# A change to a kernel

A Trainium2 kernel in Tile for eight cores. Each change is traced through the code before it is run; then its result is given, and at the end why.

## The inputs

From the reference program:

~~~python
kernel_name = 'mk_xattn_ffn_d2_seqx_r4_b1f57e'
~~~

The reference program's inputs, by name, type and shape, before any split over the cores:

~~~text
x: bfloat16 [16, 128, 256]
ctx_1024: bfloat16 [16, 128, 256]
L0_xattn_Wq: bfloat16 [256, 256]
L0_xattn_Wkv: bfloat16 [256, 512]
L0_xattn_Wout: bfloat16 [256, 256]
L0_ffn_clip_x: bfloat16 [1]
L0_ffn_clip_down: bfloat16 [1]
L0_ffn_w_gate: bfloat16 [704, 256]
L0_ffn_w_up: bfloat16 [704, 256]
L0_ffn_w_down: bfloat16 [256, 704]
L1_xattn_igate_kernel: bfloat16 [768, 4]
L1_xattn_igate_bias: bfloat16 [4]
L1_xattn_fgate_kernel: bfloat16 [768, 4]
L1_xattn_fgate_bias: bfloat16 [4]
L1_xattn_rms_scale: bfloat16 [64]
L1_ffn_gate_w: bfloat16 [256, 8]
L1_ffn_w1: bfloat16 [8, 256, 1024]
L1_ffn_w3: bfloat16 [8, 256, 1024]
L1_ffn_w2: bfloat16 [8, 1024, 256]
~~~

## The kernel

This version passes the check below. Parts that the changes do not touch are left out, as marked.

~~~python
from contextlib import ExitStack
from concourse import bass, mybir
import concourse.tile as tile
from concourse.dve_ops import TENSOR_MUL_SAT
from concourse.kernels.custom_comms.operand import DstId, remote_transfer
from concourse.libnrt import TRN2_NUM_CORES_PER_NODE, PhysicalAddress, get_dma_mask_from_physical, logical_to_physical_core_id
F32 = mybir.dt.float32
BF = mybir.dt.bfloat16
F16 = mybir.dt.float16
I32 = mybir.dt.int32
U32 = mybir.dt.uint32
ACT = mybir.ActivationFunctionType
ALU = mybir.AluOpType
AX = mybir.AxisListType
P = 128
# ... lines 16 to 29 left out
def _body(tc, nc, ins, outs, st):
    V, S, G, T, SY = nc.vector, nc.scalar, nc.gpsimd, nc.tensor, nc.sync
    big = st.enter_context(tc.sbuf_pool(name="big", bufs=1))
    kp = st.enter_context(tc.sbuf_pool(name="kp", bufs=1))
    sm = st.enter_context(tc.sbuf_pool(name="sm", bufs=1))
    front = ExitStack()
    con = front.enter_context(tc.sbuf_pool(name="con", bufs=1))
    wk = front.enter_context(tc.sbuf_pool(name="wk", bufs=2))
    x_d, c_d = ins["x"], ins["ctx_1024"]
    out = outs[0]
    slots = {}
    consts = {}
    def const(en, v):
        if (en, v) not in consts:
            r = en.alloc_register(f"c{v}")
            en.reg_mov(r, v)
            consts[en, v] = r
        return consts[en, v]
    S.preload_act_table_set("natural_log_exp_and_others")
# ... lines 49 to 51 left out
    S.dma_start(out=cx[:], in_=c_d.rearrange("b p d -> p b d"))
# ... lines 53 to 68 left out
    SY.dma_start(out=clip[:, 0:1], in_=ins["L0_ffn_clip_x"][:].unsqueeze(0).to_broadcast([P, 1]))
    SY.dma_start(out=clip[:, 1:2], in_=ins["L0_ffn_clip_down"][:].unsqueeze(0).to_broadcast([P, 1]))
# ... lines 71 to 74 left out
    for i, nm in enumerate(("L1_xattn_igate_bias", "L1_xattn_fgate_bias")):
        for b in range(2):
            SY.dma_start(out=gb[4 * b : 4 * b + 4, i : i + 1], in_=ins[nm][:].unsqueeze(1))
    rms = con.tile([P, 64], BF, name="rms")
    SY.dma_start(out=rms[:], in_=ins["L1_xattn_rms_scale"][:].unsqueeze(0).to_broadcast([P, 64]))
    gw = con.tile([P, 2, 8], BF, name="gw")
    SY.dma_start(out=gw[:], in_=ins["L1_ffn_gate_w"].rearrange("(k p) e -> p k e", p=P))
    moe_w = []
    for e in range(8):
        moe_w.append((
# ... lines 85 to 89 left out
    for e in range(8):
        moe_q.append((moe_w[e][0], ins["L1_ffn_w1"][e].rearrange("(k p) f -> p k f", p=P)))
        moe_q.append((moe_w[e][1], ins["L1_ffn_w3"][e].rearrange("(k p) f -> p k f", p=P)))
        moe_q.append((moe_w[e][2], ins["L1_ffn_w2"][e].rearrange("(c p) d -> p c d", p=P)))
    last = [None]
    def moe_load(n, after=None):
        for _ in range(min(n, len(moe_q))):
            t, src = moe_q.pop(0)
            d = SY.dma_start(out=t[:], in_=src)
            if after is not None:
                tc.add_manual_dep(d.ins, after.ins.name, mybir.DependencyInfo(mybir.DependencyClass.Sync, mybir.DependencyReason.DATA), reason="pace")
                after = None
            elif last[0] is not None:
# ... lines 103 to 105 left out
    zer = kp.tile([P, 512], BF, name="zer")
    V.memset(zer[:], 0.0)
    idb = kp.tile([P, P], BF, name="idb")
    G.memset(idb[:], 0.0)
    G.affine_select(out=idb[:], in_=idb[:], pattern=[[-1, P]], compare_op=ALU.not_equal, fill=1.0, base=0, channel_multiplier=1)
    idh = con.tile([P, P], F16, name="idh")
    G.tensor_copy(idh[:], idb[:])
# ... lines 113 to 116 left out
        G.affine_select(out=evn[r, 0:1], in_=evn[r, 0:1], pattern=[[0, 1]], compare_op=ALU.is_ge, fill=0.0, base=15, channel_multiplier=-1)
        G.affine_select(out=evn[r, 1:2], in_=evn[r, 1:2], pattern=[[0, 1]], compare_op=ALU.is_ge, fill=0.0, base=-16, channel_multiplier=1)
    oh32 = con.tile([P, 8], BF, name="oh32")
    G.memset(oh32[:], 0.0)
    for q in range(4):
        r = slice(32 * q, 32 * q + 32)
        G.affine_select(out=oh32[r], in_=oh32[r], pattern=[[1, 8]], compare_op=ALU.not_equal, fill=1.0, base=0, channel_multiplier=-1)
    vau = con.tile([P, 2, 16, 17], F16, name="vau")
    G.memset(vau[:, :, :, 16:17], 1.0)
    mneg = []
    for q in range(4):
        t = con.tile([P, 2, 32], BF, name=f"mneg{q}")
        G.memset(t[:], 0.0)
        mneg.append(t)
    ones = con.tile([P, P], BF, name="ones")
    V.memset(ones[:], 1.0)
    onef = con.tile([P, P], F32, name="onef")
    V.memset(onef[:], 1.0)
    noh = con.tile([40, 8], BF, name="noh")
    G.tensor_scalar(out=noh[:], in0=oh32[0:40], scalar1=-1.0, scalar2=None, op0=ALU.mult)
    M2 = con.tile([40, P], BF, name="M2")
    G.memset(M2[:], 0.0)
    A2 = con.tile([40, P], BF, name="A2")
    G.memset(A2[:], 0.0)
    tri = con.tile([P, P], BF, name="tri")
    G.affine_select(out=tri[:], in_=ones[:], pattern=[[1, P]], compare_op=ALU.is_gt, fill=0.0, base=0, channel_multiplier=-1)
    neg = con.tile([P, 4, P], BF, name="neg")
    G.affine_select(out=neg[:], in_=zer[:].rearrange("p (a b) -> p a b", a=4), pattern=[[0, 4], [1, P]], compare_op=ALU.is_ge, fill=-1e30, base=0, channel_multiplier=-1)
    ioti = con.tile([P, 256], I32, name="ioti")
    G.iota(ioti[:], pattern=[[1, 256]], base=0, channel_multiplier=0)
    iob = kp.tile([P, 256], BF, name="iob")
    G.tensor_copy(iob[:], ioti[:])
    io8 = con.tile([P, 8], F32, name="io8")
# ... lines 150 to 157 stand in the diff
        G.memset(t[64:128, 5:6], 1.0)
        wm.append(t)
    ln_t = {}
    def ln_bn(xin, b, tag):
        if tag not in ln_t:
            ln_t[tag] = (sm.tile([P, 2, 6], F32, name=f"st6{tag}"), sm.tile([P, 2, 2], F32, name=f"mv{tag}"), sm.tile([P, 2, 1], F32, name=f"lv{tag}"), sm.tile([P, 2, 1], F32, name=f"rs{tag}"))
        V.bn_stats(ln_t[tag][0][:, b], xin(b))
    def ln_ag(b, tag):
        V.bn_aggr(ln_t[tag][1][:, b], ln_t[tag][0][:, b])
    def ln_stats(xin, b, tag):
        ln_bn(xin, b, tag)
        ln_ag(b, tag)
    def ln_eps(bs, tag):
        st6, mv, lv, rs = ln_t[tag]
        V.tensor_scalar(out=lv[:, bs], in0=mv[:, bs, 1:2], scalar1=1e-5, scalar2=None, op0=ALU.add)
    def ln_rstd(bs, tag):
        st6, mv, lv, rs = ln_t[tag]
        S.activation(lv[:, bs], lv[:, bs], ACT.Ln)
        S.activation(rs[:, bs], lv[:, bs], ACT.Exp, scale=-0.5)
    def ln_apply(xin, dst, b, tag):
        st6, mv, lv, rs = ln_t[tag]
        V.tensor_scalar(out=dst[:, b], in0=xin(b), scalar1=mv[:, b, 0:1], scalar2=rs[:, b], op0=ALU.subtract, op1=ALU.mult)
    wT, sws, ivs, q16s = [], [], [], []
    for i in range(2):
        wT.append(con.tile([P, 2, 704], BF, name=f"wT{i}"))
        sws.append(sm.tile([P, 6], F32, name=f"sw{i}"))
        ivs.append(sm.tile([P, 6], F32, name=f"iv{i}"))
        q16s.append(con.tile([P, 6, 256], F16, name=f"q16{i}", tag=f"q16{i}"))
    dmx = sm.tile([P, 2], F32, name="dmx")
    dsc = sm.tile([P, 2], F32, name="dsc")
    div = sm.tile([P, 2], F32, name="div")
    d16 = con.tile([P, 2, 704], F16, name="d16", tag="d16")
    wdT = con.tile([P, 6, 256], BF, name="wdT")
    def w_reduce(i, part):
        lo, hi, n_p = ((0, 2, P), (2, 4, P), (4, 5, P), (5, 6, 64))[part]
        V.tensor_reduce(out=wm[i][:n_p, lo:hi], in_=wnat[i][:n_p, lo:hi], axis=AX.X, op=ALU.max, apply_absolute_value=True)
    def w_scale(i):
        V.tensor_scalar(out=sws[i][:], in0=wm[i][:], scalar1=1.0 / 127.0, scalar2=None, op0=ALU.mult)
        V.reciprocal(ivs[i][:], sws[i][:])
        for c in range(6):
            n_p = P if c < 5 else 64
            G.tensor_scalar(out=q16s[i][:n_p, c], in0=wnat[i][:n_p, c], scalar1=ivs[i][:n_p, c : c + 1], scalar2=R16, op0=ALU.mult, op1=ALU.add)
    def w_int(i):
        V.tensor_scalar(out=wnat[i][:, 0:5], in0=q16s[i][:, 0:5], scalar1=R16, scalar2=127.0, op0=ALU.subtract, op1=ALU.min)
        V.tensor_scalar(out=wnat[i][0:64, 5], in0=q16s[i][0:64, 5], scalar1=R16, scalar2=127.0, op0=ALU.subtract, op1=ALU.min)
    def d_reduce(k):
        V.tensor_reduce(out=dmx[:, k : k + 1], in_=wdn[:, k], axis=AX.X, op=ALU.max, apply_absolute_value=True)
    def d_scale():
        V.tensor_scalar(out=dsc[:], in0=dmx[:], scalar1=1.0 / 127.0, scalar2=None, op0=ALU.mult)
        V.reciprocal(div[:], dsc[:])
        for k in range(2):
            G.tensor_scalar(out=d16[:, k], in0=wdn[:, k], scalar1=div[:, k : k + 1], scalar2=R16, op0=ALU.mult, op1=ALU.add)
    def d_int():
        for k in range(2):
            V.tensor_scalar(out=wdn[:, k], in0=d16[:, k], scalar1=R16, scalar2=dsc[:, k : k + 1], op0=ALU.subtract, op1=ALU.mult)
    EN = mybir.EngineType
    cur = [None]
    def small(shape, dt, name):
        return cur[0].tile(shape, dt, name=name, tag="sml", bufs=2)
    def one(shape, dt, name):
        return cur[0].tile(shape, dt, name=name, tag="one", bufs=5)
# ... lines 219 to 224 left out
    def transposed(src, idt, dt, name, engines, by="k", alloc=one, out_dt=None):
        dst = [con.tile([P, 2, P], out_dt or dt, name=f"{name}{h}") for h in range(2)]
        for h in range(2):
            pt = alloc([P, 2, P], dt, f"p{name}{h}")
            for g in range(2):
                k, b = (h, g) if by == "k" else (g, h)
                T.transpose(pt[:, g], src[:, b, k * P : k * P + P], idt[:])
            engines[h](dst[h][:], pt[:])
# ... lines 233 to 235 left out
    def w_transpose(i, k):
        pt = one([P, 704], BF, "ptw")
        for c in range(6):
            n_p = P if c < 5 else 64
            T.transpose(pt[:, c * P : c * P + n_p], wnat[i][:n_p, c, k * P : k * P + P], idb[:n_p, :n_p])
        S.activation(wT[i][:, k], pt[:], ACT.Identity)
    def d_transpose(g):
        pt = one([P, 3, 256], BF, "ptd")
        for c3 in range(3):
            c = 3 * g + c3
            n_p = P if c < 5 else 64
            for k in range(2):
                T.transpose(pt[:n_p, c3, k * P : k * P + P], wdn[:, k, c * P : c * P + n_p], idb[:])
        if g == 0:
            S.activation(wdT[:, 0:3], pt[:], ACT.Identity)
        else:
            S.activation(wdT[:, 3:5], pt[:, 0:2], ACT.Identity)
            S.activation(wdT[0:64, 5], pt[0:64, 2], ACT.Identity)
    dum[0] = st.enter_context(tc.psum_pool(name="psD", bufs=1)).tile([P, 512], F32, name="dum")
    psA = ExitStack()
    cur[0] = psA.enter_context(tc.psum_pool(name="psA", bufs=1))
    ordered = ExitStack()
    ordered.enter_context(tc.manual_schedule(engines={EN.PE, EN.DVE, EN.Activation}))
    if True:
        for en, vals in ((T, (1, 2, 128)), (V, (1, 2, 128, 256)), (S, (1, 2, 128, 256))):
            for v in vals:
                const(en, v)
        warm(5)
        xb = lambda b: x[:, b]
        xn = con.tile([P, 2, 256], F16, name="xn")
# ... lines 266 to 268 left out
        cxT = transposed(cx, idb, BF, "cxT", (act_copy, V.tensor_copy))
        ln_rstd(slice(0, 2), "a")
        warm(2)
        kT = [con.tile([P, 2, 256], F16, name=f"kT{par}") for par in range(2)]
# ... lines 273 to 275 left out
        for t in range(2):
# ... lines 277 to 280 left out
            if t == 0:
                for par in range(2):
                    S.activation(kT[par][:, t], pk[:], ACT.Copy, scale=evn[:, par : par + 1])
        xnT = transposed(xn, idh, F16, "xnT", (V.tensor_copy, act_copy))
        for par in range(2):
            V.tensor_scalar(out=kT[par][:, 1], in0=pks[1][:], scalar1=evn[:, par : par + 1], scalar2=None, op0=ALU.mult)
        qT = [con.tile([P, 256], F16, name=f"qT{t}") for t in range(2)]
# ... lines 288 to 292 left out
        def v_proj(b):
            pv = small([P, 256], F32, "pv")
# ... lines 295 to 300 left out
        def s_unit(b, g):
# ... lines 302 to 307 left out
            V.tensor_reduce(out=mneg[2 * b + g // 2][:, g % 2, 0:4], in_=ps_s[:], axis=AX.X, op=ALU.max, negate=True)
        def m_unit(b, u, cp):
            pm = small([P, P], BF, "pm")
            r2 = slice(64 * u, 64 * u + 64)
            T.transpose(pm[r2, :], mneg[2 * b + u][:].rearrange("p a c -> p (a c)"), idb[:])
            mT = wk.tile([P, P], BF, name="mT")
            cp(mT[r2, :], pm[r2, :])
            return mT
        class Unit:
            def __init__(self, b, g):
                self.b, self.r = slice(b * P, b * P + P), slice(32 * g, 32 * g + 32)
                self.ps = one([P, 4, P], F32, "ps_t")
                self.at = wk.tile([P, 4, P], F16, name="at", bufs=4)
            def score(self, c):
                t, par = c // 2, c % 2
                T.matmul(self.ps[:, c], lhsT=kT[par][self.r, t, self.b], rhs=qT[t][self.r, self.b], start=(c == 0), stop=False, skip_group_check=True)
            def shift(self, c, mT):
                T.matmul(self.ps[:, c], lhsT=oh32[self.r, c : c + 1].to_broadcast([32, P]), rhs=mT[self.r, :], start=False, stop=(c == 3), skip_group_check=True)
            def exp(self):
                S.activation(self.at[:], self.ps[:], ACT.Exp, scale=0.25)
# ... lines 328 to 335 left out
        def av_unit(b, g, at):
            if g == 0:
                po_t[b] = small([P, 16, 17], F32, "po")
# ... lines 339 to 341 left out
        def o_norm(b):
            po = po_t[b]
            rc = sm.tile([P, 16, 1], F32, name=f"rc{b}")
            V.reciprocal(rc[:], po[:, :, 16:17])
            ob = wk.tile([P, 16, 16], F16, name="ob")
            V.tensor_tensor(out=ob[:], in0=po[:, :, 0:16], in1=rc[:].to_broadcast([P, 16, 16]), op=ALU.mult)
            return ob
        def o_T(b, ob, cp):
            pt = small([P, 2, P], F16, "pto")
            oT = con.tile([P, 2, P], F16, name=f"oT{b}")
            for k in range(2):
                T.transpose(pt[:, k], ob[:].rearrange("p h d -> p (h d)")[:, k * P : k * P + P], idh[:])
            cp(oT[:], pt[:])
            return oT
        def o_proj(b, oT):
            pw = small([P, 256], F32, "pw")
            for k in range(2):
                T.matmul(pw[:], lhsT=oT[:, k], rhs=wo[:, k], start=(k == 0), stop=(k == 1))
            V.tensor_tensor(out=x1[b][:], in0=x[:, b], in1=pw[:], op=ALU.add)
# ... lines 361 to 363 left out
        def extremes(b):
            V.tensor_reduce(out=ext[:, b, 0:1], in_=x1[b][:], axis=AX.X, op=ALU.max)
            V.tensor_reduce(out=ext[:, b, 1:2], in_=x1[b][:], axis=AX.X, op=ALU.min)
# ... lines 367 to 437 left out
        V.tensor_scalar(out=ext[:, 1], in0=ext[:, 1], scalar1=mvb[:, 1, 0:1], scalar2=rsb[:, 1], op0=ALU.subtract, op1=ALU.mult)
        V.tensor_reduce(out=ext[:, 0, 0:1], in_=h0[:, 0], axis=AX.X, op=ALU.max, apply_absolute_value=True)
        hm1 = sm.tile([P, 1], F32, name="hm01")
        V.tensor_reduce(out=hm1[:], in_=ext[:].rearrange("p a b -> p (a b)")[:, 0:4], axis=AX.X, op=ALU.max, apply_absolute_value=True)
# ... lines 442 to 457 left out
        pr0 = small([1, P], F32, "pr")
        T.transpose(pr0[:], hm1[:], idf[:])
        lm0 = sm.tile([1, 1], F32, name="lm0")
        V.tensor_reduce(out=lm0[:], in_=pr0[:], axis=AX.X, op=ALU.max)
        gcx = sm.tile([40, P], F32, name="gcx")
        S.activation(gcx[:], pgx[:], ACT.Identity, bias=gbf[:])
        tc.keep_in_program_order(S.preload_act_table_set("silu_and_others"))
        V.tensor_scalar(out=sg[:], in0=sg[:], scalar1=1.0, scalar2=None, op0=ALU.add)
        V.reciprocal(sg[:], sg[:])
        for which in range(2):
            G.tensor_scalar(out=sgr[:, which], in0=onef[0:1, :], scalar1=sg[0:1, which : which + 1], scalar2=1.0 / 127.0, op0=ALU.mult, op1=ALU.mult)
# ... lines 469 to 477 left out
        def exchange(lm, which):
# ... lines 479 to 483 left out
            pg = small([P, 8], F32, "pg")
            T.matmul(pg[:], lhsT=sgr[:, which], rhs=gm[:], start=True, stop=True)
            s = sm.tile([P, 1], F32, name=f"s{which}")
            r = V.tensor_reduce(out=s[:], in_=pg[:], axis=AX.X, op=ALU.max)
# ... lines 488 to 492 left out
        xq = wk.tile([P, 2, 256], F16, name="xq16")
        sgu = sm.tile([P, 2, 6], F32, name="sgu")
        warm(3)
        V.tensor_scalar(out=xq[:], in0=h0[:], scalar1=ix[:], scalar2=R16, op0=ALU.mult, op1=ALU.add)
        V.tensor_scalar(out=xq[:], in0=xq[:], scalar1=R16 - 128.0, scalar2=R16 + 127.0, op0=ALU.max, op1=ALU.min)
        xqT = transposed(
            xq, idh, F16, "xqT",
            (lambda o, i: V.tensor_scalar(out=o, in0=i, scalar1=R16, scalar2=None, op0=ALU.subtract), lambda o, i: S.activation(o, i, ACT.Copy, bias=-R16)),
            out_dt=BF,
        )
        for i in range(2):
            V.tensor_scalar(out=sgu[:, i], in0=sws[i][:], scalar1=sx[:], scalar2=None, op0=ALU.mult)
# ... lines 505 to 507 left out
        for c in range(6):
            n_p = P if c < 5 else 64
            pgu = one([P, 2, 256], F32, "pgu")
            ga = wk.tile([P, 256], F32, name="ga")
            for i in range(2):
                for k in range(2):
                    T.matmul(pgu[:n_p, i], lhsT=wT[i][:, k, c * P : c * P + n_p], rhs=flat(xqT[k]), start=(k == 0), stop=(k == 1))
            S.activation(ga[:n_p], pgu[:n_p, 0], ACT.Silu, scale=sgu[:n_p, 0, c : c + 1])
            V.tensor_tensor(out=hh[:n_p, c], in0=ga[:n_p], in1=pgu[:n_p, 1], op=ALU.mult)
            if c != 1:
                q = max(c - 1, 0)
                V.tensor_reduce(out=hmc[:, q : q + 1], in_=hh[:, q], axis=AX.X, op=ALU.max, apply_absolute_value=True)
        V.tensor_reduce(out=hmc[:64, 5:6], in_=hh[:64, 5], axis=AX.X, op=ALU.max, apply_absolute_value=True)
        hm2 = sm.tile([P, 1], F32, name="hm2")
        V.tensor_tensor_reduce(out=hmc[:], in0=hmc[:], in1=sgu[:, 1], scale=1.0, scalar=0.0, op0=ALU.mult, op1=ALU.max, accum_out=hm2[:])
        warm(3)
        pr1 = small([1, P], F32, "pr")
        T.transpose(pr1[:], hm2[:], idf[:])
        lm1 = sm.tile([1, 1], F32, name="lm1")
        V.tensor_reduce(out=lm1[:], in_=pr1[:], axis=AX.X, op=ALU.max)
        d_int()
        warm(1)
        d_transpose(0)
        d_transpose(1)
        warm(4)
        rm1 = con.tile([P, 64], F32, name="rm1")
        G.tensor_scalar(out=rm1[:], in0=rms[:], scalar1=1.0, scalar2=None, op0=ALU.add)
        cau = con.tile([P, 2, 4, P], F16, name="cau")
        cxh = cx[:].rearrange("p b (h d) -> p b h d", d=64)
        G.tensor_copy(cau[:, :, :, 0:64], cxh)
        for b in range(2):
# ... lines 539 to 546 stand in the diff
        for k in range(2):
            T.matmul(pgs[:], lhsT=oneh[:].to_broadcast([P, P]), rhs=gw[:, k], start=(k == 0), stop=(k == 1))
        ngs = sm.tile([P, 8], F32, name="ngs")
        S.activation(ngs[:], pgs[:], ACT.Copy, scale=-1.0)
        sh, ih = exchange(lm1, 1)
        hA = con.tile([P, 3, 256], F16, name="hA", tag="q160")
        hB = con.tile([P, 3, 256], F16, name="hB", tag="d16")
        hq = con.tile([P, 6, 256], BF, name="hq", tag="q161")
        shu = sm.tile([P, 6], F32, name="shu")
        x2 = [con.tile([P, 256], F32, name=f"x2{b}") for b in range(2)]
        x2b = lambda b: x2[b][:]
        V.tensor_scalar(out=shu[:], in0=sgu[:, 1], scalar1=ih[:], scalar2=None, op0=ALU.mult)
        warm(6)
        for c in range(3):
            S.activation(hA[:, c], hh[:, c], ACT.Copy, scale=shu[:, c : c + 1], bias=R16)
        tc.keep_in_program_order(S.preload_act_table_set("natural_log_exp_and_others"))
        for c in range(3, 6):
            n_p = P if c < 5 else 64
            V.tensor_scalar(out=hB[:n_p, c - 3], in0=hh[:n_p, c], scalar1=shu[:n_p, c : c + 1], scalar2=R16, op0=ALU.mult, op1=ALU.add)
        cuts = ((hB[:, 0:2], hq[:, 3:5]), (hB[0:64, 2], hq[0:64, 5]))
        for t, o in cuts:
            V.tensor_scalar(out=t, in0=t, scalar1=R16 - 128.0, scalar2=R16 + 127.0, op0=ALU.max, op1=ALU.min)
        for t, o in cuts:
            V.tensor_scalar(out=o, in0=t, scalar1=R16, scalar2=None, op0=ALU.subtract)
        V.tensor_scalar(out=hA[:], in0=hA[:], scalar1=R16 - 128.0, scalar2=R16 + 127.0, op0=ALU.max, op1=ALU.min)
        V.tensor_scalar(out=hq[:, 0:3], in0=hA[:], scalar1=R16, scalar2=None, op0=ALU.subtract)
        pd = [one([P, 256], F32, "pd") for b in range(2)]
        for b, half in ((0, (3, 4, 5)), (1, (3, 4, 5)), (0, (0, 1, 2)), (1, (0, 1, 2))):
            for c in half:
                n_p = P if c < 5 else 64
                T.matmul(pd[b][:], lhsT=hq[:n_p, c, b * P : b * P + P], rhs=wdT[:n_p, c], start=(c == 3), stop=(c == 2))
# ... lines 578 to 584 left out
        qn = con.tile([P, 2, 256], F16, name="qn")
        for b in range(2):
            V.scalar_tensor_tensor(out=x2[b][:], in0=pd[b][:], scalar=sh[:], in1=x1[b][:], op0=ALU.mult, op1=ALU.add)
# ... lines 588 to 590 left out
        pgt = small([40, P], F32, "pgt")
        T.matmul(pgt[:], lhsT=idf[0:40, 0:40], rhs=gcx[:], start=True, stop=False)
        pD = [one([P, 4, P], F32, f"pD{b}") for b in range(2)]
        for b in range(2):
            T.matmul(pD[b][:], lhsT=idb[:], rhs=neg[:], start=True, stop=False, skip_group_check=True)
        qnT = [con.tile([P, 2, P], F16, name=f"qnT{b}") for b in range(2)]
        warm(4)
        for b in range(2):
            pt = small([P, 2, P], F16, "pqn") if b == 0 else one([P, 2, P], F16, "pqn")
            for k in range(2):
                T.transpose(pt[:, k], qn[:, b, k * P : k * P + P], idh[:])
            (V.tensor_copy if b == 0 else act_copy)(qnT[b][:], pt[:])
# ... lines 603 to 617 left out
        V.tensor_scalar(out=lf[:], in0=pgt[0:8], scalar1=0.0, scalar2=None, op0=ALU.min)
# ... lines 619 to 621 left out
        V.tensor_tensor(out=lf[:], in0=lf[:], in1=ab[:], op=ALU.subtract)
        Cc = sm.tile([8, P], F32, name="Cc")
        V.tensor_tensor_scan(out=Cc[:], data0=one8[:], data1=lf[:], initial=0.0, op0=ALU.mult, op1=ALU.add)
        aa = sm.tile([8, P], F32, name="aa")
        V.tensor_tensor(out=aa[:], in0=ig[:], in1=Cc[:], op=ALU.subtract)
        MM = sm.tile([8, P], F32, name="MM")
        V.tensor_tensor_scan(out=MM[:], data0=aa[:], data1=aa[:], initial=-3e38, op0=ALU.max, op1=ALU.max)
        G.tensor_copy(A2[0:8, :], aa[:])
        G.tensor_tensor(out=A2[32:40, :], in0=aa[:], in1=A2[0:8, :], op=ALU.subtract)
        warm(9)
        V.tensor_copy(M2[0:8, :], MM[:])
        V.tensor_tensor(out=M2[32:40, :], in0=MM[:], in1=M2[0:8, :], op=ALU.subtract)
        mt = sm.tile([8, P], F32, name="mt")
        V.tensor_tensor(out=mt[:], in0=Cc[:], in1=MM[:], op=ALU.add)
# ... lines 636 to 638 left out
        V.scalar_tensor_tensor(out=nmc[:], in0=mvc[:, :, 0:1], scalar=-1.0, in1=rsc[:], op0=ALU.mult, op1=ALU.mult)
# ... lines 640 to 642 left out
        for t, by in ((ngr, rsc), (ngm, nmc)):
            for b in range(2):
                G.tensor_scalar(out=t[:, b], in0=ngs[:], scalar1=by[:, b], scalar2=None, op0=ALU.mult)
        dT = [con.tile([P, 4, P], F32, name=f"dT{b}") for b in range(2)]
        for b in range(2):
            T.matmul(pD[b][:], lhsT=A2[:], rhs=oh32[0:40, 4 * b : 4 * b + 4].unsqueeze(2).to_broadcast([40, 4, P]), start=False, stop=False, skip_group_check=True)
            for h in range(4):
                bh = 4 * b + h
                T.matmul(pD[b][:, h], lhsT=noh[:, bh : bh + 1].to_broadcast([40, P]), rhs=M2[:], start=False, stop=(h == 3), skip_group_check=True)
            S.activation(dT[b][:], pD[b][:], ACT.Exp)
        pT = small([P, 8], F32, "pT")
# ... lines 654 to 657 left out
        cT = [[con.tile([P, 2, P], F16, name=f"cT{b}{par}") for par in range(2)] for b in range(2)]
        pc = [one([P, 4, P], F32, f"pc{b}") for b in range(2)]
        pnn = [small([P, 4], F32, "pnn") for b in range(2)]
        x3 = [kp.tile([P, 256], F32, name=f"x3{b}") for b in range(2)]
        x3b = lambda b: x3[b][:]
        sq = [wk.tile([P, 4, 64], F32, name=f"sq{b}", bufs=1) for b in range(2)]
        tt = [wk.tile([P, 4, 64], F32, name=f"tt{b}", bufs=1) for b in range(2)]
# ... lines 665 to 668 left out
        for b in range(2):
            for par in range(2):
                V.scalar_tensor_tensor(out=cT[b][par][:], in0=pS[par][:, b], scalar=0.125, in1=dT[b][:].rearrange("p (k r) t -> p k r t", r=2)[:, :, par], op0=ALU.mult, op1=ALU.mult)
# ... lines 672 to 677 left out
        V.tensor_scalar(out=em[:], in0=em[:], scalar1=1e-6, scalar2=None, op0=ALU.add)
        for b in range(2):
            V.scalar_tensor_tensor(out=nn[:, b], in0=pnn[b][:], scalar=1e-6, in1=em[:, b], op0=ALU.add, op1=ALU.max)
            V.tensor_reduce(out=ms[b][:], in_=sq[b][:], axis=AX.X, op=ALU.add)
            V.scalar_tensor_tensor(out=n2[:, b], in0=nn[:, b], scalar=64e-6, in1=nn[:, b], op0=ALU.mult, op1=ALU.mult)
            V.tensor_tensor(out=ms[b][:], in0=ms[b][:], in1=n2[:, b], op=ALU.add)
            S.activation(ms[b][:], ms[b][:], ACT.Ln, scale=1.0 / 64.0)
            S.activation(cf[b][:], ms[b][:], ACT.Exp, scale=-0.5)
        def x3_mul(b):
            V.tensor_tensor(out=tt[b][:], in0=pc[b][:, :, 64:128], in1=cf[b][:].unsqueeze(2).to_broadcast([P, 4, 64]), op=ALU.mult)
        warm(10)
        xs = con.tile([P, 2, 256], F16, name="xs")
        yT = [con.tile([P, 2, P], F16, name=f"yT{b}") for b in range(2)]
        pl = [None, None]
        for b in range(2):
            x3_mul(b)
            V.tensor_tensor(out=x3[b][:], in0=tt[b][:].rearrange("p h d -> p (h d)"), in1=x2[b][:], op=ALU.add)
            S.activation(xs[:, b], x3[b][:], ACT.Identity, scale=rsc[:, b], bias=nmc[:, b])
        ln_bn(x3b, 0, "d")
        for b in range(2):
            pt = one([P, 2, P], F16, f"pyT{b}")
            for k in range(2):
                T.transpose(pt[:, k], xs[:, b, k * P : k * P + P], idh[:])
            (V.tensor_copy if b == 0 else act_copy)(yT[b][:], pt[:])
# ... lines 702 to 710 left out
        ix8 = sm.tile([P, 2, 8], U32, name="ix8")
        V.tensor_tensor(out=zb[:, 0], in0=ngm[:, 0], in1=pl[0][:], op=ALU.add)
        ln_ag(1, "d")
        V.scalar_tensor_tensor(out=z[:, 0], in0=ngr[:, 0], scalar=mvd[:, 0, 0:1], in1=zb[:, 0], op0=ALU.mult, op1=ALU.add)
        ln_eps(slice(0, 2), "d")
        ln_rstd(slice(0, 2), "d")
        V.max(out=mx8[:, 0], in_=z[:, 0])
        V.max_index(out=ix8[:, 0], in_max=mx8[:, 0], in_values=z[:, 0])
        V.tensor_tensor(out=zb[:, 1], in0=ngm[:, 1], in1=pl[1][:], op=ALU.add)
        V.scalar_tensor_tensor(out=z[:, 1], in0=ngr[:, 1], scalar=mvd[:, 1, 0:1], in1=zb[:, 1], op0=ALU.mult, op1=ALU.add)
        V.max(out=mx8[:, 1], in_=z[:, 1])
        V.max_index(out=ix8[:, 1], in_max=mx8[:, 1], in_values=z[:, 1])
        nmr = sm.tile([P, 2, 1], F32, name="nmr")
        rr = sm.tile([P, 2, 1], F32, name="rr")
        G.tensor_scalar(out=nmr[:], in0=mvd[:, :, 0:1], scalar1=-1.0, scalar2=None, op0=ALU.mult)
        G.tensor_tensor(out=nmr[:], in0=nmr[:], in1=rsd[:], op=ALU.mult)
        G.tensor_tensor(out=rr[:], in0=rsd[:], in1=isc[:], op=ALU.mult)
        y = kp.tile([P, 2, 256], F16, name="y")
        for b in range(2):
            S.activation(y[:, b], x3[b][:], ACT.Identity, scale=rsd[:, b], bias=nmr[:, b])
        ixf = sm.tile([P, 2, 2], F32, name="ixf")
        V.tensor_copy(ixf[:], ix8[:, :, 0:2])
        oh = sm.tile([P, 2, 2, 8], F32, name="oh")
        V.tensor_tensor(out=oh[:], in0=io8[:].unsqueeze(1).unsqueeze(1).to_broadcast([P, 2, 2, 8]), in1=ixf[:].unsqueeze(3).to_broadcast([P, 2, 2, 8]), op=ALU.is_equal)
        mk = sm.tile([P, 2, 8], BF, name="mk")
        V.tensor_tensor(out=mk[:], in0=oh[:, :, 0], in1=oh[:, :, 1], op=ALU.add)
        dl = sm.tile([P, 2, 1], F32, name="dl")
        V.tensor_tensor(out=dl[:], in0=mx8[:, :, 1:2], in1=mx8[:, :, 0:1], op=ALU.subtract)
        V.tensor_tensor(out=dl[:], in0=dl[:], in1=rr[:], op=ALU.mult)
        S.activation(dl[:], dl[:], ACT.Exp)
# ... lines 741 to 754 stand in the diff
        T.matmul(pp[:, 1], lhsT=ones[:], rhs=mk[:, 0], start=False, stop=True)
        T.matmul(dum[0][:, 256:512], lhsT=idf[:], rhs=x3[1][:], start=False, stop=False, skip_group_check=True)
# ... lines 757 to 785 stand in the diff
    ps = st.enter_context(tc.psum_pool(name="ps2", bufs=1))
    if True:
        acc = dum[0][:].rearrange("p (b d) -> p b d", b=2)
        lastsel = [None]
        def select(e, en=G):
            Se = kp.tile([P, 2, 256], BF, name="Se", bufs=4)
            for b in range(2):
                lastsel[0] = en.tensor_scalar(out=Se[:, b], in0=iob[:], scalar1=pos[:, b, e : e + 1], scalar2=None, op0=ALU.is_equal)
            return Se
        def gather(e, Se):
            pg = ps.tile([P, 2, 256], F32, name="pg", tag="g", bufs=1)
            for k in range(2):
                for b in range(2):
                    T.matmul(pg[:, k].shape_from_register(rt["n"][e]), lhsT=y[:, b, k * P : k * P + P], rhs=Se[:, b].shape_from_register(rt["n"][e]), start=(b == 0), stop=(b == 1))
            return pg
        def gathered(e, pg):
            yg = kp.tile([P, 2, 256], BF, name="yg", bufs=2)
            V.tensor_copy(yg[:].shape_from_register(rv["n"][e]), pg[:].shape_from_register(rv["n"][e]))
            return yg
        def turn(e, Se):
            pt = ps.tile([P, 512], F32, name="pst", bufs=1)
            pb = pt[:, 0:256].bitcast(BF).rearrange("p (s b t) -> p s b t", s=2, b=2)
            for sb in range(2):
                for b in range(2):
                    T.matmul(pt[:, 256 + sb : 257 + sb], lhsT=Se[:, b, sb * P : sb * P + P], rhs=wh[:, b, e : e + 1], start=(b == 0), stop=(b == 1))
# ... lines 811 to 823 stand in the diff
            pa = [ps.tile([P, 2, 256], F32, name=f"pa{i}", bufs=2) for i in range(2)]
            for i in range(2):
                for ch in range(2):
                    c = 2 * cp + ch
                    for k in range(2):
                        T.matmul(pa[i][:, ch].shape_from_register(rt["n"][e]), lhsT=moe_w[e][i][:, k, c * P : c * P + P], rhs=yg[:, k].shape_from_register(rt["n"][e]), start=(k == 0), stop=(k == 1))
            sl = wk.tile([P, 2, 256], BF, name="sl")
            S.activation(sl[:].shape_from_register(ra["n"][e]), pa[0][:].shape_from_register(ra["n"][e]), ACT.Silu)
            V.custom_op(
                TENSOR_MUL_SAT,
                out=hT[:, 2 * cp : 2 * cp + 2, 0:255].shape_from_register(rv["n"][e]),
                in0=pa[1][:, :, 0:255].shape_from_register(rv["n"][e]),
                in1=sl[:, :, 0:255].shape_from_register(rv["n"][e]),
                s0=3.38e38,
                s1=-3.38e38,
            )
        def down(e, hT):
            po = ps.tile([P, 2, 256], F32, name="po2", tag="g", bufs=1)
            for d in range(2):
                for c in range(8):
# ... lines 844 to 889 stand in the diff
            if 0 < e < 5:
                Ses[e + 3] = select(e + 3)
            if e == 4:
                for t in (every, hT7):
                    d = G.memset(t[:], 0.0)
                    tc.add_manual_dep(d.ins, lastsel[0].ins.name, mybir.DependencyInfo(mybir.DependencyClass.NoSync, mybir.DependencyReason.DATA), reason="order")
            if 0 < e < 7:
# ... lines 897 to 923 stand in the diff
    with tc.collective(replica_groups=RG, shared_outs=[every[:]], sems=7) as cc:
        for arm in tc.SwitchCoreId([mybir.EngineType.Pool, mybir.EngineType.SP, mybir.EngineType.Activation], n=ARMS):
            me, to, masks = route(arm)
            if me == 0:
                cc.wait_entry_barrier(synchronizes=[every[:]])
                for r in range(7, 0, -1):
                    cc.wait_inc(cc.sems[r - 1], masks[r].bit_count(), acquire=[every[:, r - 1]])
                for r in (0, 7, 6, 5, 4, 3, 2, 1):
                    en = (S, SY)[r % 2]
                    en.dma_start(out=out[2 * r : 2 * r + 2].rearrange("b p d -> p b d"), in_=every[:, r - 1].rearrange("p (b d) -> p b d", b=2) if r else yo[:])
            else:
                pa = PhysicalAddress.from_phys(to)
                cc.remote_dma_fused([
                    remote_transfer(
                        dst_ids=[DstId(rid=pa.rid, pnc=pa.pnc)],
                        dma_engine_mask=masks[me],
                        remote_sem=cc.sems[me - 1].sem,
                        src=yo[:].rearrange("p b d -> p (b d)"),
                        dst=every[:, me - 1],
                    )
                ])
~~~

## The check

Each version is built for the chip and then run in the instruction-level simulator with its race detector on. The run must end, and the outputs must be finite and agree with the reference within bounds. A version can fail by a data race, a semaphore race, a deadlock, NaN or inf, wrong values, a read of memory that it has not written, or a refusal by the build. The simulator fills memory that was never written with NaN and refuses most reads of bytes that still belong to an earlier tile. Tile gives a tile its slot at its first write; tiles of one tag take their slots in the order in which the code first writes them, while other ready work may be reordered; a deadlock over slots is found when the kernel is built.

## Change 1, to the kernel above

~~~diff
--- before.py
+++ after.py
@@ -150,8 +150,12 @@
     G.tensor_copy(io8[:], ioti[:, 0:8])
     idf = kp.tile([P, P], F32, name="idf")
     G.tensor_copy(idf[:], idb[:])
-    ots = [kp.tile([P, 2, 256], BF, name=f"ot{q}") for q in range(2)]
-    ST1 = [kp.tile([P, 2, P], BF, name=f"ST1{e}") for e in range(8)]
+    iog = kp.tile([P, 512], F16, name="iog")
+    for h in range(2):
+        G.tensor_scalar(out=iog[:, 256 * h : 256 * h + 256], in0=ioti[:], scalar1=256 * h, scalar2=None, op0=ALU.add)
+    otG = kp.tile([P, 2, 768], BF, name="otG")
+    ST1 = kp.tile([P, 2, P], BF, name="ST1")
+    op8 = sm.tile([P, 8], F32, name="op8")
     wm = []
     for i in range(2):
         t = sm.tile([P, 6], F32, name=f"wmx{i}")
@@ -539,8 +543,8 @@
             G.tensor_tensor(out=cau[:, b, :, 64:128], in0=cxh[:, b], in1=rm1[:].unsqueeze(1).to_broadcast([P, 4, 64]), op=ALU.mult)
         one8 = sm.tile([8, P], F32, name="one8")
         G.memset(one8[:], 1.0)
-        for t in ots + ST1:
-            G.memset(t[:], 0.0)
+        for t, v in ((otG, 0.0), (ST1, 0.0), (op8, 1.0)):
+            G.memset(t[:], v)
         oneh = sm.tile([P, 1], F16, name="oneh")
         G.memset(oneh[:], 1.0)
         pgs = small([P, 8], F32, "pgs")
@@ -741,14 +745,16 @@
         S.activation(dl[:], dl[:], ACT.Identity, bias=1.0)
         ohd = sm.tile([P, 2, 8], F32, name="ohd")
         G.tensor_tensor(out=ohd[:], in0=oh[:, :, 0], in1=oh[:, :, 1], op=ALU.subtract)
-        tc.keep_in_program_order(S.preload_act_table_set("silu_and_others"))
         warm(4)
         T.matmul(dum[0][:, 0:256], lhsT=idf[:], rhs=x3[0][:], start=True, stop=False, skip_group_check=True)
         wa = sm.tile([P, 2, 1], F32, name="wa")
         wh = sm.tile([P, 2, 8], F16, name="wh")
-        pn = small([1, 8], F32, "pn")
-        for b in range(2):
-            T.matmul(pn[:], lhsT=ones[:, 0:1], rhs=mk[:, b], start=(b == 0), stop=(b == 1))
+        pn = small([P, 8], F32, "pn")
+        for b in range(2):
+            T.matmul(pn[:], lhsT=ones[:], rhs=mk[:, b], start=(b == 0), stop=(b == 1))
+        cnt = sm.tile([P, 8], F32, name="cnt")
+        S.activation(cnt[:], pn[:], ACT.Copy)
+        tc.keep_in_program_order(S.preload_act_table_set("silu_and_others"))
         pp = small([P, 2, 8], F32, "pp")
         T.matmul(pp[:, 0], lhsT=tri[:], rhs=mk[:, 0], start=True, stop=True)
         T.matmul(pp[:, 1], lhsT=tri[:], rhs=mk[:, 1], start=True, stop=False)
@@ -757,29 +763,33 @@
         ni = sm.tile([1, 8], I32, name="ni")
         mi = sm.tile([1, 8], I32, name="mi")
         n1 = sm.tile([1, 8], F32, name="n1")
-        V.tensor_scalar(out=ni[:], in0=pn[:], scalar1=1.0, scalar2=None, op0=ALU.max)
-        V.tensor_scalar(out=n1[:], in0=pn[:], scalar1=128.0, scalar2=127.0, op0=ALU.is_gt, op1=ALU.mult)
+        V.tensor_scalar(out=ni[:], in0=pn[0:1], scalar1=1.0, scalar2=None, op0=ALU.max)
+        G.tensor_scalar(out=n1[:], in0=cnt[0:1], scalar1=128.0, scalar2=127.0, op0=ALU.is_gt, op1=ALU.mult)
         pos = sm.tile([P, 2, 8], F32, name="pos")
         V.scalar_tensor_tensor(out=pos[:], in0=pp[:], scalar=1.0, in1=mk[:], op0=ALU.add, op1=ALU.mult)
         V.tensor_scalar(out=pos[:], in0=pos[:], scalar1=-1.0, scalar2=None, op0=ALU.add)
-        V.tensor_scalar(out=mi[:], in0=n1[:], scalar1=1.0, scalar2=None, op0=ALU.add)
+        G.tensor_scalar(out=mi[:], in0=n1[:], scalar1=1.0, scalar2=None, op0=ALU.add)
         psA.close()
     front.close()
     wk = st.enter_context(tc.sbuf_pool(name="wk2", bufs=2))
-    def shapes(en, src, name, dims):
-        rv = [en.alloc_register(f"{name}{q}") for q in range(8)]
+    def shapes(en, src, name, dims, n=8):
         one_, cs = const(en, 1), [(const(en, a), const(en, b)) for a, b in dims]
-        en.load(rv, src[:])
+        if (en, name) not in loaded:
+            loaded[en, name] = [en.alloc_register(f"{name}{q}") for q in range(n)]
+            en.load(loaded[en, name], src)
+        rv = loaded[en, name]
         res = []
         for a, b in cs:
             slot = slots.get(en, 0)
-            slots[en] = slot + 8
-            regs = [en.shape_register(slot + q) for q in range(8)]
-            for g in range(0, 8, 4):
-                en.move_shape(regs[g : g + 4], [[(one_, rv[q]), (a, b), (one_, one_), (one_, one_)] for q in range(g, g + 4)])
+            slots[en] = slot + n
+            regs = [en.shape_register(slot + q) for q in range(n)]
+            for g in range(0, n, 4):
+                q1 = min(g + 4, n)
+                en.move_shape(regs[g:q1], [[(one_, rv[q]), (a, b), (one_, one_), (one_, one_)] for q in range(g, q1)])
             res.append(regs)
         return res
     rt, ra, rv = {}, {}, {}
+    loaded = {}
     hTs = [wk.tile([P, 8, 256], BF, name=f"hT{q}", bufs=1) for q in range(2)]
     hT7 = wk.tile([P, 8, 256], BF, name="hT7", bufs=1)
     every = wk.tile([P, 7, 512], BF, name="every", bufs=1)
@@ -811,13 +821,13 @@
             for b in range(2):
                 T.transpose(pb[:, 0, b], Se[:, b, 0:P], idb[:])
             for b in range(2):
-                T.matmul(pb[:, 1, b].shape_from_register(rt["m"][e]), lhsT=Se[:, b, P : 2 * P], rhs=idb[:].shape_from_register(rt["m"][e]), is_transpose=True, start=True, stop=True)
+                T.matmul(pb[:, 1, b].shape_from_register(rt["m"][0]), lhsT=Se[:, b, P : 2 * P], rhs=idb[:].shape_from_register(rt["m"][0]), is_transpose=True, start=True, stop=True)
             return pt, pb
         def turned(e, pt, pb):
-            ST = wk.tile([P, 2, P], BF, name="ST", bufs=5)
-            ws = wk.tile([P, 2], F32, name="ws", bufs=5)
+            ST = wk.tile([P, 2, P], BF, name="ST", bufs=1)
+            ws = wk.tile([P, 2], F32, name="ws", bufs=1)
             S.activation(ST[:], pb[:, 0], ACT.Copy)
-            S.activation(ST1[e][:].shape_from_register(ra["m"][e]), pb[:, 1].shape_from_register(ra["m"][e]), ACT.Copy)
+            S.activation(ST1[:].shape_from_register(ra["m"][0]), pb[:, 1].shape_from_register(ra["m"][0]), ACT.Copy)
             S.activation(ws[:], pt[:, 256:258], ACT.Copy)
             return ST, ws
         def up(e, cp, yg, hT):
@@ -844,46 +854,88 @@
                     T.matmul(po[:, d].shape_from_register(rt["n"][e]), lhsT=moe_w[e][2][:, c, d * P : d * P + P], rhs=hT[:, c].shape_from_register(rt["n"][e]), start=(c == 0), stop=(c == 7))
             return po
         def lower(e, po):
-            S.activation(ots[e % 2][:].shape_from_register(ra["n"][e]), po[:].shape_from_register(ra["n"][e]), ACT.Copy)
-        def back(e):
-            ot = ots[e % 2]
-            pt = ps.tile([P, 512], F32, name="pot", bufs=1)
-            pb = pt[:, 0:256].bitcast(BF).rearrange("p (s d t) -> p s d t", s=2, d=2)
-            for d in range(2):
-                T.transpose(pb[:, 0, d], ot[:, d, 0:P], idb[:])
-            for d in range(2):
-                T.matmul(pb[:, 1, d].shape_from_register(rt["m"][e]), lhsT=ot[:, d, P : 2 * P], rhs=idb[:].shape_from_register(rt["m"][e]), is_transpose=True, start=True, stop=True)
-            return pb
+            S.activation(otG[:, :, bass.ds(offr[e], 256)] if e else otG[:, :, 0:256], po[:], ACT.Copy)
+        STg = [wk.tile([P, 2, 2, P], BF, name=f"STg{q}", bufs=1) for q in range(2)]
+        oeg = [wk.tile([P, 2, 2, P], BF, name=f"oeg{q}", bufs=1) for q in range(2)]
+        sel = [wk.tile([P, 2, 512], BF, name=f"sel{k}", bufs=1) for k in range(2)]
+        def turn_packed(q):
+            pt = ps.tile([P, 512], F32, name="pst", bufs=1)
+            pb = pt[:, 0:256].bitcast(BF).rearrange("p (j b t) -> p j b t", j=2, b=2)
+            for j in range(2):
+                for b in range(2):
+                    T.transpose(pb[:, j, b], sel[0][:, b, 256 * q + P * j : 256 * q + P * j + P], idb[:])
+            S.activation(STg[q][:], pb, ACT.Copy)
+        def back_packed(q):
+            pt = ps.tile([P, 512], F32, name=("pot", "pst")[q], bufs=1)
+            pb = pt[:, 0:256].bitcast(BF).rearrange("p (j d t) -> p j d t", j=2, d=2)
+            for j in range(2):
+                for d in range(2):
+                    T.transpose(pb[:, j, d], otG[:, d, 256 * q + P * j : 256 * q + P * j + P], idb[:])
+            if q == 0:
+                S.activation(oeg[q][:], pb, ACT.Copy)
+            else:
+                V.tensor_copy(oeg[q][:], pb)
+        def scatter_packed():
+            for q in range(2):
+                for j in range(2):
+                    for b in range(2):
+                        T.matmul(acc[:, b], lhsT=STg[q][:, j, b], rhs=oeg[q][:, j].rearrange("p d t -> p (d t)"), start=False, stop=False, skip_group_check=True)
         def gated(e, ws, pb):
-            oe = wk.tile([P, 2, 2, P], BF, name="oe", bufs=3)
+            oe = wk.tile([P, 2, 2, P], BF, name="oe", bufs=1)
             V.tensor_scalar(out=oe[:, 0], in0=pb[:, 0], scalar1=ws[:, 0:1], scalar2=None, op0=ALU.mult)
-            V.tensor_scalar(out=oe[:, 1].shape_from_register(rv["m"][e]), in0=pb[:, 1].shape_from_register(rv["m"][e]), scalar1=ws[:, 1:2], scalar2=None, op0=ALU.mult)
+            V.tensor_scalar(out=oe[:, 1].shape_from_register(rv["m"][0]), in0=pb[:, 1].shape_from_register(rv["m"][0]), scalar1=ws[:, 1:2], scalar2=None, op0=ALU.mult)
             return oe
         def scatter(e, ST, oe):
             for b in range(2):
                 T.matmul(acc[:, b], lhsT=ST[:, b], rhs=oe[:, 0].rearrange("p d t -> p (d t)"), start=False, stop=(e == 7), skip_group_check=True)
-                T.matmul(acc[:, b].rearrange("p (d t) -> p d t", d=2).shape_from_register(rt["mm"][e]), lhsT=ST1[e][:, b], rhs=oe[:, 1].shape_from_register(rt["mm"][e]), start=False, stop=(e == 7), skip_group_check=True)
+                T.matmul(acc[:, b].rearrange("p (d t) -> p d t", d=2).shape_from_register(rt["mm"][0]), lhsT=ST1[:, b], rhs=oe[:, 1].shape_from_register(rt["mm"][0]), start=False, stop=(e == 7), skip_group_check=True)
         def down_last(e, hT, between):
             po = ps.tile([P, 2, 2, P], F32, name="po3", tag="pa0", bufs=2)
             for c in range(8):
                 if c in between:
                     between[c]()
                 T.matmul(po[:, 0], lhsT=hT[:, c, 0:P], rhs=moe_w[e][2][:, c].rearrange("p (d t) -> p d t", d=2), start=(c == 0), stop=False, skip_group_check=True)
-                T.matmul(po[:, 1].shape_from_register(rt["mm"][e]), lhsT=hT[:, c, P : 2 * P], rhs=moe_w[e][2][:, c].rearrange("p (d t) -> p d t", d=2).shape_from_register(rt["mm"][e]), start=False, stop=(c == 7), skip_group_check=True)
+                T.matmul(po[:, 1].shape_from_register(rt["mm"][0]), lhsT=hT[:, c, P : 2 * P], rhs=moe_w[e][2][:, c].rearrange("p (d t) -> p d t", d=2).shape_from_register(rt["mm"][0]), start=False, stop=(c == 7), skip_group_check=True)
             return po
         Ses = {2: select(2), 3: select(3)}
-        (rt["n"],) = shapes(T, ni, "n", ((1, 1),))
+        (rt["n"],) = shapes(T, ni[:], "n", ((1, 1),))
         Se = select(0, V)
         V.reciprocal(wa[:], dl[:])
         Ses[1] = select(1, V)
-        (rv["n"],) = shapes(V, ni, "n", ((256, 2),))
-        (ra["n"],) = shapes(S, ni, "n", ((256, 2),))
+        (rv["n"],) = shapes(V, ni[:], "n", ((256, 2),))
+        (ra["n"],) = shapes(S, ni[:], "n", ((256, 2),))
+        pz = ps.tile([P, 512], F32, name="pz", tag="g", bufs=1)
+        T.matmul(pz[:], lhsT=ST1[:, 0], rhs=otG[:, 0, 0:512], start=True, stop=True)
         yg = gathered(0, gather(0, Se))
         for b in range(2):
             V.scalar_tensor_tensor(out=wh[:, b], in0=ohd[:, b], scalar=wa[:, b], in1=oh[:, b, 1], op0=ALU.mult, op1=ALU.add)
-        rt["m"], rt["mm"] = shapes(T, mi, "m", ((1, 1), (128, 2)))
-        STs, oes = {}, {}
+        off = sm.tile([P, 8], F32, name="off")
+        offi = sm.tile([1, 8], I32, name="offi")
+        V.tensor_tensor_scan(out=off[:], data0=op8[:], data1=cnt[:], initial=0.0, op0=ALU.mult, op1=ALU.add)
+        V.tensor_tensor(out=off[:], in0=off[:], in1=cnt[:], op=ALU.subtract)
+        V.tensor_copy(offi[:], off[0:1])
         Ses[0] = Se
+        g = sm.tile([P, 2, 2], F32, name="g")
+        wb = sm.tile([P, 2, 1], F32, name="wb")
+        posg = sm.tile([P, 2, 8], F32, name="posg")
+        ohp = sm.tile([P, 2, 2, 8], F32, name="ohp")
+        offr = []
+        def place():
+            V.memset(off[:, 7:8], -4096.0)
+            V.tensor_scalar(out=wb[:], in0=wa[:], scalar1=-1.0, scalar2=1.0, op0=ALU.mult, op1=ALU.add)
+            V.tensor_tensor(out=posg[:], in0=pos[:], in1=off[:].unsqueeze(1).to_broadcast([P, 2, 8]), op=ALU.add)
+            V.tensor_tensor(out=ohp[:], in0=oh[:], in1=posg[:].unsqueeze(2).to_broadcast([P, 2, 2, 8]), op=ALU.mult)
+            V.tensor_reduce(out=g[:], in_=ohp[:], axis=AX.X, op=ALU.add)
+        def select_packed(k, b):
+            V.tensor_scalar(out=sel[k][:, b], in0=iog[:], scalar1=g[:, b, k : k + 1], scalar2=(wa, wb)[k][:, b], op0=ALU.is_equal, op1=ALU.mult)
+        def select_both(b):
+            V.tensor_tensor(out=sel[0][:, b], in0=sel[0][:, b], in1=sel[1][:, b], op=ALU.add)
+        packed = {
+            1: [place],
+            2: [lambda: select_packed(0, 0), lambda: select_packed(1, 0)],
+            3: [lambda: select_both(0), lambda: select_packed(0, 1)],
+            4: [lambda: select_packed(1, 1), lambda: select_both(1)],
+        }
         for e in range(8):
             hT = hTs[e % 2] if e < 7 else hT7
             up(e, 0, yg, hT)
@@ -897,27 +949,35 @@
                 yg_n = gathered(e + 1, gather(e + 1, Ses[e + 1]))
             up(e, 1, yg, hT)
             if e == 0:
-                (ra["m"],) = shapes(S, mi, "m", ((128, 2),))
-            if e == 0:
                 yg_n = gathered(1, gather(1, Ses[1]))
-                (rv["m"],) = shapes(V, mi, "m", ((128, 2),))
-            if e > 1:
-                oes[e - 2] = gated(e - 2, STs[e - 2][1], back(e - 2))
-            tn = turn(e, Ses.pop(e))
+                offr = [None] + [S.value_load(offi[:, q : q + 1], min_val=0, max_val=512) for q in range(1, 7)]
+            todo = packed.get(e, ())
+            if todo:
+                todo[0]()
+            if e == 5:
+                turn_packed(0)
+                for en, d in ((T, rt), (S, ra), (V, rv)):
+                    r = shapes(en, mi[:, 7:8], "m", ((1, 1), (128, 2)) if en is T else ((128, 2),), n=1)
+                    d["m"] = r[0]
+                    d["mm"] = r[-1]
+            if e == 6:
+                turn_packed(1)
+            if e == 7:
+                tn = turn(7, Ses[7])
             up(e, 2, yg, hT)
-            STs[e] = turned(e, *tn)
+            if e == 7:
+                ST, ws = turned(7, *tn)
             if e > 0:
                 lower(e - 1, down(e - 1, hTs[(e - 1) % 2]))
+            if len(todo) > 1:
+                todo[1]()
             up(e, 3, yg, hT)
-            if 1 < e < 7:
-                scatter(e - 2, STs.pop(e - 2)[0], oes.pop(e - 2))
             yg = yg_n
-        def finish_6():
-            oes[6] = gated(6, STs[6][1], back(6))
-        po = down_last(7, hT7, {2: finish_6})
-        scatter(5, STs[5][0], oes[5])
-        scatter(6, STs[6][0], oes[6])
-        scatter(7, STs[7][0], gated(7, STs[7][1], po))
+        back_packed(0)
+        back_packed(1)
+        po = down_last(7, hT7, {})
+        scatter_packed()
+        scatter(7, ST, gated(7, ws, po))
         yo = kp.tile([P, 2, 256], BF, name="yo")
         S.activation(yo[:], acc, ACT.Copy)
     ordered.close()
~~~

### Trace

1. Hunks in order.
 - Constants: `ots` and eight `ST1` give way to `iog` [P,512] F16, `otG` [P,2,768] BF, one `ST1` and `op8`.
 - Memsets: `otG` and `ST1` to 0, `op8` to 1.
 - Counts: `pn` grows to [P,8]; ACT copies it to `cnt`; the Silu preload moves after that copy.
 - `n1` and `mi` move to GpSimd; `shapes` gains `n` and `loaded`.
 - `turn`/`turned` use register set 0; `ST`, `ws` and `oe` drop to one buffer.
 - `lower` writes 256 columns of `otG` at a register offset and reads all of `po`. `back` is replaced by `turn_packed`, `back_packed` and `scatter_packed`.
 - Before the loop: `pz` in tag "g", then the offset scan.
 - Loop and tail: packed work for experts 0 to 6, the old path for expert 7.

2. `iog`: for h = 0 and 1, GpSimd writes 0..255 and 256..511 from `ioti`. Every value below 2048 is exact in F16. Both halves are written before any `select_packed`.

3. Does GpSimd now touch PSUM? `G.tensor_scalar(out=n1[:], in0=cnt[0:1], ...)` reads SBUF, and `S.activation(cnt[:], pn[:], ACT.Copy)` makes the PSUM read. `mi` becomes 1 or 128 as before. `pn` comes from `lhsT=ones[:]`, so each partition holds the counts, which the per-partition scan needs. This closes.

4. Offsets: the scan computes off[q] = off[q-1]*1 + cnt[q], and subtracting `cnt` makes it exclusive. With 256 tokens and two choices the total is 512, so off[6] <= 512 and 512 + 256 = 768, exactly the width of `otG`. `value_load(... max_val=512)` agrees. The `offi` copy precedes `V.memset(off[:, 7:8], -4096.0)` on the same Vector queue, and ACT loads only q = 1..6. Bounds hold.

5. Positions: `oh` times `posg`, summed over 8 experts, leaves pos + off for the chosen expert. For expert 7 it is negative and matches no `iog` entry. Weights: `wh` = oh0*wa + oh1*(1-wa); `sel` uses `wa` for k = 0 and `wb` = 1-wa for k = 1. These agree. The weight now rounds to bf16, about 0.2 percent, beside other bf16 roundings. Not a clear fault.

6. Vector order: `place` at e=1; `select_packed(0,0)` and `(1,0)` at e=2; `select_both(0)` and `(0,1)` at e=3; `(1,1)` and `select_both(1)` at e=4. `turn_packed(0)` at e=5 reads a finished `sel[0]`. `wa` is written by `V.reciprocal` before the loop.

7. `shapes` with n=1: g=0, q1=1, one register, one shape. On T two dims give slots 8 and 9 after the eight of "n", so `d["m"]` and `d["mm"]` differ. The load at e=5 precedes the first use at e=7. `loaded` exists before the first call.

8. PSUM slots: g 1, pst 1, pa0 2, pa1 2 and pot 1 make seven, with `dum` eight banks, as before. pst goes turn_packed(0), turn_packed(1), turn(7), back_packed(1); each reader stands earlier in program order than the next writer. No slot cycle. `Se` is released earlier than before, after `gather`, except for Se[7].

9. Does any path read part of a tile that its own writers did not fill? `turn_packed` and `back_packed` write all 2x2x128 bf16 entries before reading `pb`. `turned(7)` and `gated(7)` keep register shapes for the second half, and `ST1` has a memset under its partial write.

10. That leaves `lower`. `down` allocates `po = ps.tile([P, 2, 256], F32, name="po2", tag="g", bufs=1)` and writes `po[:, d].shape_from_register(rt["n"][e])`, so only n columns for d = 0 and 1. The old reader had the shape `ra["n"][e]`; the new one is `S.activation(..., po[:], ACT.Copy)`, all 256 columns of each half. With n = 64 (512 choices over 8 experts), columns 64..255 are read and this `po` has not written them.

11. Does `pz` close that? `T.matmul(pz[:], lhsT=ST1[:, 0], rhs=otG[:, 0, 0:512], start=True, stop=True)` writes all 512 F32 of the bank with zeros, so the bytes are finite and not NaN. But `pz` is its own tile of tag "g", bufs=1. The order of first writes in that slot is pz, pg(0), pg(1), then po(0) at e=1 (or pg(2) just before it, as `gather(e + 1, ...)` stands earlier). Each `gather` also writes n columns only. So at the first `lower(0, ...)` the columns above n hold data of `pz` or of a `pg`, not of `po`.

12. The check refuses most reads of bytes that still belong to an earlier tile. No instruction writes those columns under the name `po` before ACT reads them. A first_mm matmul clears the written bits of the bank but not its data, as the Trainium skill's PSUM page says, so `start=(c == 0)` does not refill them either. The middle trip, lower(3), and the last, lower(6), meet the same gap unless a count is 256.

13. Would the values have been right? The surplus lands in `otG` above off[e]+n and is overwritten by the next `lower`, in ACT order; what remains after expert 6 meets zero rows of `STg`. Finite surplus times zero is harmless. So arithmetic is not at fault, only the ownership of the bytes read.

14. Remaining: `scatter_packed` accumulates into `acc` with start=False, and expert 7 ends with stop=True. SBUF: `kp` loses about 1.5 KiB and `wk2` gains about 4 KiB in space that `front` released; small growth.

15. Weighing: the full-width read of `po` is met at e=1 on every schedule, ahead of any later doubt such as bf16 weights. `pz` removes NaN but belongs to another tile. The forecast is a refused read of another tile's data; the doubt is whether priming the slot through `pz` satisfies the simulator.

Verdict before the run: it reads memory that it has not written, or goes out of bounds (chance of passing: 36 in 100).

### Result

The version read memory that it had not written, or went out of bounds.

~~~text
concourse.bass_interp.WorkerFailure: Worker process crashed during simulation: 1 (exit code 1), 2 (exit code 1), 3 (exit code 1), 4 (exit code 1), 5 (exit code 1), 6 (exit code 1), 7 (exit code 1), 8 (exit code 1)
Worker 1 raised RuntimeError: Attempt to read data for psum tensor po2_1402 (id: 96) accessed memory that's potentially conflicting with
- pz_1215 (line 907, id: 78)
- pg_1364 (line 806, id: 91)
~~~

## Trying a fix

Steps 10 to 12 found this fault. The message's po2_1402 is the `po` of `down`; pz_1215 (line 907) and pg_1364 (line 806) are the earlier "g" tiles whose columns the full-width `lower` reads. The repair must write all 512 columns under `po` itself.

~~~diff
--- before.py
+++ after.py
@@ -850,7 +850,8 @@
         def down(e, hT):
             po = ps.tile([P, 2, 256], F32, name="po2", tag="g", bufs=1)
+            T.matmul(po[:].rearrange("p d t -> p (d t)"), lhsT=zer[:, 0:P], rhs=zer[:], start=True, stop=False, skip_group_check=True)
             for d in range(2):
                 for c in range(8):
-                    T.matmul(po[:, d].shape_from_register(rt["n"][e]), lhsT=moe_w[e][2][:, c, d * P : d * P + P], rhs=hT[:, c].shape_from_register(rt["n"][e]), start=(c == 0), stop=(c == 7))
+                    T.matmul(po[:, d].shape_from_register(rt["n"][e]), lhsT=moe_w[e][2][:, c, d * P : d * P + P], rhs=hT[:, c].shape_from_register(rt["n"][e]), start=False, stop=(c == 7), skip_group_check=True)
             return po
         def lower(e, po):
~~~

The zero product of `zer` fills one 2 KiB bank under `po` and sets its written bits, so the eight products per half add onto zero and `lower` reads only its own tile. No tile, slot or SBUF byte is added. The doubts are the code that the crash hid: the register offsets into `otG`, the packed selection and its bf16 weights, and the late "m" registers. They read as sound. Chance of passing: 77 in 100.

The patched version passed the check.

The run confirms the cause and the register offsets; it was the simulator's, not a chip's. The patch cures the fault, at one more product in each of seven `down` calls. "The repair must write all 512 columns" is false: a reader cut to the count would also do, if its `otG` shape steps 768 and not 256 between halves. `pz` now looks redundant; no run left it out or tested that reader.

## Why change 1 failed

The deciding rule comes from the stated check and the message: most reads through one tile of bytes that an earlier tile wrote, and that the tile's own writers have not, are refused, finite or not. Before change 1 the reader carried `shape_from_register(ra["n"][e])`, so it stopped at the same column as the writer.

By the code a chip would not be harmed by the failing version (not run): the surplus is finite, later `lower` calls overwrite it, and what remains meets zero rows of `STg`. Slot reuse already orders the accesses.

The trace in hindsight. Step 10 decided it by comparing the extents of writer and reader; step 12 applied the ownership rule.

Step 11 is false in "pg(1), then po(0) at e=1 (or pg(2) just before it": `if 0 < e < 7` admits e=1, so pg(2) always precedes po(0) and the order is pz, pg(0), pg(1), pg(2), po(0). The finding stands.

Recounted and sound: the 768 columns of step 4, the eight banks of step 8, the 1.5 KiB saved and roughly 4 KiB gained in step 14.

The result settles the doubt in step 15: priming through `pz` does not satisfy the simulator. The bf16 weights of step 5 stay in the patched version and are within bounds there.

To carry over. When a change widens the reader of a tile, as by dropping its register shape, compare its extent with what the writers of that same tile fill; zeroing the slot through another tile of the tag makes the bytes finite but does not give them to the tile being read.
